# A change to a kernel

A Trainium2 kernel in raw Bass. Each change is traced through the code before it is run; then its result is given, and at the end why.

## The kernel

This version passes the check below. Parts that the changes do not touch are left out, as marked.

~~~python
from contextlib import ExitStack
import concourse.bass as bass
from concourse import mybir
F32 = mybir.dt.float32
F32R = mybir.dt.float32r
I32 = mybir.dt.int32
ALU = mybir.AluOpType
ACT = mybir.ActivationFunctionType
AX_X = mybir.AxisListType.X
P = 128
BATCH, SEQ, FEAT = 32, 32, 512
TOK = BATCH * SEQ
HEADS, HD = 32, 128
INNER = HEADS * HD
KC = FEAT // P
G = TOK // P
BPG = P // SEQ
HALF = TOK // 2
QUAD = 4
NQ = HEADS // QUAD
NCOND, NLORA, RANK = 16, 16, 32
# ... lines 22 to 30 left out
PI_F32 = 3.1415925
LN2_HI, LN2_LO = 0.693359375, -2.12194440e-4
# ... lines 33 to 39 stand in the diff
            return scope.enter_context(nc.sbuf_tensor(name, shape, dt))
        def sem(name):
            return ctx.enter_context(nc.semaphore(name))
        def overlay(*lots):
            made = []
            for n, lot in enumerate(lots):
                scope = ctx if n == len(lots) - 1 else ExitStack()
                made.append([sb(name, shape, dt, scope) for name, shape, dt in lot])
                if scope is not ctx:
                    scope.close()
            return made
        psum = ctx.enter_context(nc.psum_tensor("psum", [P, 8 * 512], F32))
        def bank(n, width=512):
# ... lines 53 to 59 stand in the diff
        var_k = sb("var_k", [P, G, 32])
        var_q = sb("var_q", [P, G])
        row_max = sb("row_max", [P, QUAD * G])
        row_sum = sb("row_sum", [P, QUAD * G])
# ... lines 64 to 70 stand in the diff
            return params[:, PARAM[name], :]
# ... lines 72 to 108 stand in the diff
        small = sb("small", [P, 16, 32])
        SM = {n: i for i, n in enumerate("log_dt dt ea xr th den rden thx ex t0 t1 er ei nr ni t2".split())}
        SM["cr2"], SM["ci2"] = SM["xr"], SM["th"]
        def sm(name, lo=0, hi=P):
            return small[lo:hi, SM[name], :]
# ... lines 114 to 120 stand in the diff
        mixw_mm, mixw_ok = sem("mixw_mm"), sem("mixw_ok")
        mix_mm, mixhi_ok, mixlo_ok = sem("mix_mm"), sem("mixhi_ok"), sem("mixlo_ok")
        gqk_ok = sem("gqk_ok")
        w_in = [sem("w_in0"), sem("w_in1")]
        whi_ok, wlo_ok = sem("whi_ok"), sem("wlo_ok")
        q_mm, k_mm, s_mm = sem("q_mm"), sem("k_mm"), sem("s_mm")
        q_sq, k_sq, q_ok, k_ok, s_ok, sum_ok = (sem(n) for n in ("q_sq", "k_sq", "q_ok", "k_ok", "s_ok", "sum_ok"))
        ssm, ang_ok, fn_ok, tab_ok = (sem(n) for n in ("ssm", "ang_ok", "fn_ok", "tab_ok"))
        kern_mm, kern_ok, kern_d, kpad_out = sem("kern_mm"), sem("kern_ok"), sem("kern_d"), sem("kpad_out")
        vk_mm, vq_mm, var_ok, std_ok, norm = (sem(n) for n in ("vk_mm", "vq_mm", "var_ok", "std_ok", "norm"))
        bo_in, acc_set = sem("bo_in"), sem("acc_set")
        wv_in, wo_in = sem("wv_in"), sem("wo_in")
        wvhi_ok, wvlo_ok, wohi_ok, wolo_ok = sem("wvhi_ok"), sem("wvlo_ok"), sem("wohi_ok"), sem("wolo_ok")
# ... lines 134 to 144 stand in the diff
        x_rows = x.rearrange("(g p) f -> p g f", p=P)
        out_rows = out.rearrange("(g p) f -> g p f", p=P)
# ... lines 147 to 149 left out
        def every_partition(ap, n, parts=P):
            return bass.AP(ap.tensor, 0, [[0, parts], [1, n]])
        def repeat(ap, axis, n):
            dims = [list(d) for d in ap.ap]
            dims.insert(axis, [0, n])
            return bass.AP(ap.tensor, ap.offset, dims)
        def backwards(ap):
            dims = [list(d) for d in ap.ap]
# ... lines 158 to 162 left out
        def quadrant(b):
            return slice(32 * b, 32 * b + 32)
        block = ctx.enter_context(nc.Block())
        @block.sync
        def _(sp):
            def load_x(n):
                sp.dma_start(x_nat[:, 2 * n:2 * n + 2, :], x_rows[:, 2 * n:2 * n + 2, :]).then_inc(x_in[n], 16)
            load_x(0)
            load_x(1)
            def load_qk(h, slot):
                for m in range(2):
                    sp.dma_start(w_raw[:, slot, m], wqk_cols[m][:, :, bass.ds(h * HD, HD)]).then_inc(w_in[slot], 16)
            load_qk(0, 0)
# ... lines 176 to 181 stand in the diff
                    load_qk(i * 2 + j, j)
            def load_v(t):
# ... lines 184 to 190 stand in the diff
            sp.dma_start(kpad[:, P:].rearrange("h (a c) -> a h c", a=CA), k_sb[:]).then_inc(kpad_out, 16)
            with sp.Fori(1, NQ) as t:
                sp.wait_ge(wvlo_ok, t)
                load_v(t)
                sp.wait_ge(wolo_ok, t)
                load_o(t)
            sp.wait_ge(kpad_out, 32)
# ... lines 198 to 218 stand in the diff
            for n in range(2):
                sp.wait_ge(out_dma[n], 16 * G // 2)
        @block.gpsimd
        def _(pool):
            gp = nc.gpsimd
# ... lines 224 to 237 stand in the diff
                             pattern=[[-1, P]], channel_multiplier=1).then_inc(const_ok, 1)
            pool.wait_ge(c_in, 16)
            for part in range(2):
                src = prm_nat[:, 9, :].rearrange("h (n two) -> h n two", two=2)[:, :, part]
                gp.tensor_copy(prm_nat[:, 7 + part, :].rearrange("h (d n) -> h d n", d=2),
# ... lines 243 to 249 stand in the diff
                ins.then_inc(ssm, 1)
                pool.wait_ge(ssm, count[0])
            gp.iota(lidx[:], [[P, KC]], base=0, channel_multiplier=1, allow_small_or_imprecise_dtypes=True)
            step(gp.tensor_copy(len_f[:], len_i[:]))
# ... lines 254 to 263 stand in the diff
            gp.iota(mult[:, 32:64], [[0, 2], [32, 16]], base=0, channel_multiplier=0, allow_small_or_imprecise_dtypes=True)
            gp.memset(mult[:, 64:66], 1.0)
# ... lines 266 to 350 left out
            gp.tensor_tensor(ang[:, 32:48, :], ang[:, 32:48, :], ang[:, 48:64, :], ALU.add).then_inc(tab_ok, 1)
            gp.memset(kzero[:], 0.0).then_inc(kern_d, 1)
            pool.wait_ge(kern_ok, 1)
            gp.tensor_tensor(k_sb[0:1, :, 0], k_sb[0:1, :, 0], d_row[:, :], ALU.add).then_inc(kern_d, 1)
            pool.wait_ge(bo_in, 16)
            for g in range(G):
                gp.tensor_tensor(backwards(acc[:, g, :].rearrange("p (c n) -> p c n", n=P)),
                                 x_nat[:, g, :].rearrange("p (c n) -> p c n", n=P),
# ... lines 359 to 381 stand in the diff
            for n in range(2):
                last = mm(bank(n), onehot[:].rearrange("n q b -> n (q b)"), cond_nat[:, 512 * n:512 * n + 512],
# ... lines 384 to 438 left out
            def value_group(t, g, free=True):
                if free:
                    pe.wait_ge(v_ok, t * G + (g - 1))
                product3(bank(g % 2),
                         [(mix_hi[:, c, P * g:P * g + P], mix_lo[:, c, P * g:P * g + P],
                           wv_hi[:, c, :], wv_lo[:, c, :]) for c in range(KC)]).then_inc(v_mm, 1)
            def attend(t, first=False):
# ... lines 446 to 452 stand in the diff
                        last = mm(bank(2 + u % 4)[:, P * (g % 4):P * (g % 4) + P],
                                  v_sb[:, g, HD * h:HD * h + HD], p_blocks[:, h, g, :], start=True, stop=True)
                    last.then_inc(pv_mm, 1)
            def project_group(t, g, free=True):
                if free:
                    pe.wait_ge(acc_ok, t * 8 + (g - 1))
                tok = slice(P * g, P * g + P)
                product3(bank(6 + g % 2),
                         [(attn_hi[:, h, tok], attn_lo[:, h, tok], wo_hi[:, h, :], wo_lo[:, h, :])
                          for h in range(QUAD)]).then_inc(wo_mm, 1)
            def project(t, first=False):
                pe.wait_ge(wolo_ok, t + 1)
# ... lines 465 to 483 left out
            pe.wait_ge(s_ok, HEADS)
# ... lines 485 to 488 left out
            project(0, first=True)
            with pe.Fori(1, NQ - 1) as t:
                attend(t)
                pe.wait_ge(wvlo_ok, t + 2)
                for g in range(G):
# ... lines 494 to 507 stand in the diff
                    pe.wait_ge(x2p_ok, g - 3)
                for c in range(KC):
                    last = nc.tensor.transpose(bank(2 + g % 4)[:, P * c:P * c + P], acc[:, g, P * c:P * c + P],
# ... lines 511 to 548 stand in the diff
                    if u >= 2:
                        pe.wait_ge(y_ok, u - 1)
                    if s == 0:
                        pe.wait_ge(toep_in0, 16)
                    if s == 16:
                        pe.wait_ge(toep_in1, 16)
                toep = toep0 if s < 16 else toep1
                for d in range(KC):
                    last = mm(bank(2 + (s // 4) % 2)[:, P * (s % 4) + 32 * d:P * (s % 4) + P],
                              toep[:, s % 16, P * d:P * d + P], x2p[:, s, 0:KC - d, :],
                              start=(d == 0), stop=(d == KC - 1), skip_group_check=True)
                if s % 4 == 3:
                    last.then_inc(conv_mm, 1)
            def down(g):
# ... lines 563 to 593 stand in the diff
            spacer = act.alloc_register("spacer")
            def here(index):
# ... lines 596 to 599 left out
            act.dma_start(cond_i[:], every_partition(cond_idx, BATCH, NCOND)).then_inc(cond_in, 16)
            act.dma_start(cond_nat[:], cond_w.rearrange("n c d -> n (c d)")).then_inc(cond_in, 16)
            act.dma_start(prm_nat[:, 9, :], ssm_c.rearrange("h n two -> h (n two)")).then_inc(c_in, 16)
            for n, v in enumerate((bq, bk, gq, gk, bv)):
                act.dma_start(prm_nat[:, n, :], v.rearrange("(h d) -> h d", d=HD)).then_inc(prm_in, 16)
            for n, v in ((5, log_a), (6, a_im)):
                for k in range(2):
# ... lines 607 to 613 stand in the diff
                    last = sc.activation(w_hi[:, slot, m].rearrange("p c n -> p (c n)"),
                                         w_raw[:, slot, m].rearrange("p c n -> p (c n)"), ACT.Copy)
# ... lines 616 to 618 left out
            for g in range(G):
                act.wait_ge(mix_mm, g + 1)
                sc.activation(mix_hi[:, :, P * g:P * g + P],
                              bank(2 + g % 6).rearrange("p (c t) -> p c t", c=KC), ACT.Copy).then_inc(mixhi_ok, 1)
            act.wait_ge(prm_mm, 1)
            sc.activation(params[:].rearrange("p n h -> p (n h)"), bank(1, 288), ACT.Copy).then_inc(prm_ok, 1)
            def head(h, slot, first=False, last_head=False, w_count=None):
                if not last_head:
                    act.wait_ge(w_in[1 - slot], w_count)
                    if not first:
                        act.wait_ge(k_mm, h * 2)
                    split_hi(h + 1, 1 - slot)
                for n in range(2):
                    tok = slice(HALF * n, HALF * n + HALF)
                    act.wait_ge(q_mm, h * 2 + n + 1)
                    if n == 0 and not (isinstance(h, int) and h < 2):
                        act.wait_ge(sum_ok, h * 2 - 2)
                    at = here(h)
                    sc.activation(sq[:, slot, 0, tok], bank(n), ACT.Square,
                                  bias=params[:, PARAM["bq"], bass.ds(at, 1)]).then_inc(q_sq, 1)
                for n in range(2):
                    tok = slice(HALF * n, HALF * n + HALF)
                    act.wait_ge(k_mm, h * 2 + n + 1)
                    at = here(h)
                    sc.activation(sq[:, slot, 1, tok], bank(2 + n), ACT.Square,
                                  bias=params[:, PARAM["bk"], bass.ds(at, 1)]).then_inc(k_sq, 1)
                    if n == 0 and not (isinstance(h, int) and h < 2):
                        act.wait_ge(s_mm, h - 1)
                    at = here(h)
                    sc.activation(qk_sb[:, slot, 1, tok], bank(2 + n), ACT.Identity,
                                  bias=params[:, PARAM["bk"], bass.ds(at, 1)]).then_inc(k_ok, 1)
# ... lines 650 to 657 left out
            sc.activation(sm("thx"), sm("xr"), ACT.Tanh, scale=0.5).then_inc(fn_ok, 1)
            sc.activation(ang[:], ang[:], ACT.Sin).then_inc(fn_ok, 1)
            heads(12, HEADS // 2 - 1)
            head(HEADS - 2, 0, w_count=16 * HEADS)
            act.wait_ge(kern_mm, 1)
            act.wait_ge(kern_d, 1)
# ... lines 664 to 669 stand in the diff
            def value_out(t, g):
                act.wait_ge(v_mm, t * G + (g + 1))
                sc.activation(v_sb[:, g, :], bank(g % 2), ACT.Copy).then_inc(v_ok, 1)
# ... lines 673 to 681 stand in the diff
                                  bias=params[:, PARAM["bv"], bass.ds(at, 1)]).then_inc(ahi_ok, 1)
            def split_o(t):
                act.wait_ge(wo_in, t * 16 + 16)
                sc.activation(chunks_backwards(wo_hi), wo_raw[:].rearrange("p h (c n) -> p (h c) n", n=P),
                              ACT.Copy).then_inc(wohi_ok, 1)
            def split_v(t):
                act.wait_ge(wv_in, t * 16 + 16)
                act.wait_ge(v_mm, t * G)
                sc.activation(wv_hi[:].rearrange("p c n -> p (c n)"), wv_raw[:].rearrange("p c n -> p (c n)"),
                              ACT.Copy).then_inc(wvhi_ok, 1)
# ... lines 692 to 710 left out
            split_v(2)
            with act.Fori(1, NQ - 2) as t:
# ... lines 713 to 739 stand in the diff
            v.memset(mix_w[:], 0.0).then_inc(zero_ok, 1)
            dve.wait_ge(cond_in, 32)
            v.tensor_copy(cond_f[:], cond_i[:]).then_inc(condf_ok, 1)
            dve.wait_ge(condf_ok, 1)
            dve.wait_ge(sel_const, 1)
            v.tensor_scalar(onehot[:], repeat(cond_f[:], 1, BPG), cond_no[:, 0:1], None, ALU.is_equal).then_inc(hot_ok, 1)
# ... lines 746 to 766 left out
            def extract(h):
                dve.wait_ge(s_mm, h + 1)
                dst = scores[:].rearrange("p h g k -> p (h g k)")[:, bass.ds(h * (G * 32), G * 32)]
                for b in range(BPG):
                    src = bank(4, 1024)[quadrant(b), :].rearrange("p (g k) -> p g k", g=G)[:, :, quadrant(b)]
                    last = v.tensor_copy(dst[quadrant(b), :].rearrange("p (g k) -> p g k", g=G), src)
                last.then_inc(s_ok, 1)
            def head(h, slot, first=False, last_head=False):
                if not last_head:
                    if not first:
                        dve.wait_ge(k_mm, h * 2)
                    split_lo(h + 1, 1 - slot)
                for n in range(2):
                    tok = slice(HALF * n, HALF * n + HALF)
                    dve.wait_ge(q_sq, h * 2 + n + 1)
                    if n == 0 and not (isinstance(h, int) and h < 2):
                        dve.wait_ge(s_mm, h - 1)
                    v.tensor_scalar(qk_sb[:, slot, 0, tok], bank(n), params[:, PARAM["bq"], bass.ds(h, 1)],
                                    gqk[:, bass.ds(h, 1)], ALU.add, ALU.mult).then_inc(q_ok, 1)
# ... lines 786 to 792 stand in the diff
                        dve.wait_ge(done, h * 2 + 2)
                    if not first:
                        dve.wait_ge(sum_ok, h * 2 + (m - 1))
# ... lines 796 to 806 stand in the diff
                    dve.wait_ge(wvhi_ok, t + 1)
                for c in parts:
# ... lines 809 to 814 stand in the diff
            for b in range(BPG):
                src = bank(6, 1024)[quadrant(b), :].rearrange("p (g k) -> p g k", g=G)[:, :, quadrant(b)]
                v.tensor_scalar(var_k[quadrant(b)], src, 1.0 / INNER, RMS_EPS, ALU.mult, ALU.add).then_inc(var_ok, 1)
            dve.wait_ge(vq_mm, 1)
            v.tensor_scalar(var_q[:], bank(2, G), 1.0 / INNER, RMS_EPS, ALU.mult, ALU.add).then_inc(var_ok, 1)
# ... lines 820 to 838 left out
            def soft_max(t):
                src = scores[:].rearrange("p h g k -> p (h g k)")[:, bass.ds(t * (QUAD * G * 32), QUAD * G * 32)]
# ... lines 841 to 847 left out
            def soft_norm(t):
                dve.wait_ge(e_ok, t + 1)
                v.tensor_reduce(row_sum[:], flat(sm_e), AX_X, ALU.add).then_inc(soft, 1)
# ... lines 851 to 853 left out
                v.tensor_tensor(flat(sm_e), flat(sm_e), repeat(row_inv[:], 2, 32), ALU.mult).then_inc(soft, 1)
                dve.wait_ge(soft, t * 6 + 6)
                dve.wait_ge(pv_mm, t * 8) if not isinstance(t, int) or t > 0 else None
                for b in range(BPG):
                    last = v.transpose(p_blocks[quadrant(b), :, :, quadrant(b)].rearrange("p h g q -> p (h g) q"),
                                       sm_e[quadrant(b)].rearrange("p h g k -> p (h g) k"))
                last.then_inc(p_ok, 1)
            soft_max(0)
# ... lines 862 to 870 stand in the diff
                                           params[:, PARAM["bv"], bass.ds(t * QUAD + h, 1)],
                                           attn_hi[:, h, tok].bitcast(F32), ALU.add, ALU.subtract).then_inc(alo_ok, 1)
            def split_o(t):
                dve.wait_ge(wohi_ok, t + 1)
                v.tensor_tensor(chunks_backwards(wo_lo), wo_raw[:].rearrange("p h (c n) -> p (h c) n", n=P),
                                chunks_backwards(wo_hi).bitcast(F32), ALU.subtract).then_inc(wolo_ok, 1)
            def accumulate(t, groups, first=False):
                for g in groups:
                    dve.wait_ge(wo_mm, t * 8 + (g + 1))
                    if not first:
                        dve.wait_ge(acc_ok, t * 8 + (g - 7))
                    v.tensor_tensor(acc[:, g, :], bank(6 + g % 2), acc[:, g, :], ALU.add).then_inc(acc_ok, 1)
            def quad(t, first=False, split=True):
# ... lines 884 to 888 left out
                for c in range(KC):
                    if split:
                        split_v(t + 2, (c,))
                    accumulate(t, (3 + c,), first)
                accumulate(t, (7,), first)
            dve.wait_ge(acc_set, G)
            quad(0, first=True)
# ... lines 896 to 921 stand in the diff
                    dve.wait_ge(out_mm, g - 1)
                v.tensor_copy(ax[0:2 * RANK, g % 2, :], bank(4 + g % 2)[0:2 * RANK, 0:P]).then_inc(ax_ok, 1)
            down_out(0)
            for g in range(G):
                if g + 1 < G:
                    down_out(g + 1)
                dve.wait_ge(out_mm, g + 1)
                if g >= 2:
                    dve.wait_ge(out_dma[g % 2], 16 * (g // 2))
                v.tensor_tensor(o_stage[:, g % 2, :].rearrange("p (c n) -> p c n", n=P),
                                bank(6 + g % 2).rearrange("p (c n) -> p c n", n=P),
                                backwards(acc[:, g, :].rearrange("p (c n) -> p c n", n=P)), ALU.add).then_inc(out_ok, 1)
# ... lines 934 to 946 left out
def kernel(**inputs):
# ... lines 948 to 951 left out
    arrays, args = {}, {}
# ... lines 953 to 958 stand in the diff
    result = run_bass_kernel_spmd(nc, [arrays], core_ids=[0])
    return result.results[0]["out_dram"].reshape(BATCH, SEQ, FEAT)
~~~

## The check

Each version is built for the chip and then run in the instruction-level simulator with its race detector on. The run must end, and the outputs must be finite and agree with the reference within bounds. A version can fail by a data race, a semaphore race, a deadlock, NaN or inf, wrong values, a read of memory that it has not written, or a refusal by the build. The simulator fills memory that was never written with NaN and refuses most reads of bytes that still belong to an earlier tile.

## Change 1, to the kernel above

~~~diff
--- before.py
+++ after.py
@@ -33,7 +33,7 @@
 EXP_COEFFS = [1 / 5040, 1 / 720, 1 / 120, 1 / 24, 1 / 6, 1 / 2, 1.0, 1.0]
 def build_program(nc, x, cond_idx, lengths, cond_w, wq, bq, wk, bk, wv, bv, wo, bo, gq, gk,
                   log_dt, ssm_c, log_a, a_im, ssm_d, gate, ffn_w, ffn_b, lora_a, lora_b,
-                  lora_as, lora_bs, kpad, out):
+                  lora_as, lora_bs, kpad, a_scr, b_scr, bs_scr, out):
     ctx = ExitStack()
     with ctx:
         def sb(name, shape, dt=F32, scope=ctx):
@@ -53,7 +53,6 @@
             return psum[:, n * 512:n * 512 + width]
         ident = sb("ident", [P, P])
         ones = sb("ones", [P, P])
-        delta32 = sb("delta32", [P, 32])
         params = sb("params", [P, 9, 32])
         gqk = sb("gqk", [P, HEADS])
         inv_norm = sb("inv_norm", [P, G, 32])
@@ -64,7 +63,6 @@
         row_inv = sb("row_inv", [P, QUAD * G])
         lidx = sb("lidx", [P, KC])
         mask = sb("mask", [P, KC, BATCH])
-        gate_p = sb("gate_p", [P, 4, G])
         d_row = sb("d_row", [1, 32])
         PARAM = dict(bq=0, bk=1, gq=2, gk=3, bv=4, log_a=5, a_im=6, c_re=7, c_im=8)
         def param(name):
@@ -72,37 +70,44 @@
         (toep1,), (mix_hi, mix_lo) = overlay(
             [("toep1", [P, 16, 512], F32)],
             [("mix_hi", [P, KC, TOK], F32R), ("mix_lo", [P, KC, TOK], F32R)])
-        (mix_w, mix_t, cond_nat, cond_i, cond_f, cond_no, onehot, prm_nat, delta, len_i, len_f, gate_b), (toep0,), (scores,) = overlay(
+        (mix_w, mix_t, cond_nat, cond_i, cond_f, cond_no, onehot, prm_nat, len_i, len_f), (toep0,), (scores,) = overlay(
             [("mix_w", [P, G, P], F32), ("mix_t", [P, 32, BATCH], F32), ("cond_nat", [NCOND, 32 * 32], F32),
              ("cond_i", [NCOND, BATCH], I32), ("cond_f", [NCOND, BATCH], F32), ("cond_no", [NCOND, 1], F32),
              ("onehot", [NCOND, BPG, BATCH], F32),
-             ("prm_nat", [32, 10, P], F32), ("delta", [P, BPG, 32], F32),
-             ("len_i", [P, BATCH], I32), ("len_f", [P, BATCH], F32), ("gate_b", [P, G, NLORA], F32)],
+             ("prm_nat", [32, 10, P], F32),
+             ("len_i", [P, BATCH], I32), ("len_f", [P, BATCH], F32)],
             [("toep0", [P, 16, 512], F32)],
             [("scores", [P, HEADS, G, 32], F32)])
         (ang, expo, mult, quarter), (acc,) = overlay(
             [("ang", [P, 67, 32], F32), ("expo", [P, 48, 32], F32), ("mult", [P, 67], F32),
              ("quarter", [P, 67], F32)],
             [("acc", [P, G, FEAT], F32)])
-        (turns, prod), (k_sb, kzero, bo_rows), (gate_sel,), (sm_s, sm_e) = overlay(
+        (turns, prod), (k_sb, kzero, bo_rows), (o_stage,), (sm_s, sm_e) = overlay(
             [("turns", [P, 32, 32], F32), ("prod", [P, 32, 32], F32)],
             [("k_sb", [CA, 32, CL], F32), ("kzero", [32, P], F32), ("bo_rows", [P, FEAT], F32)],
-            [("gate_sel", [P, 4, G, RANK], F32)],
+            [("o_stage", [P, 2, FEAT], F32)],
             [("sm_s", [P, QUAD, G, 32], F32), ("sm_e", [P, QUAD, G, 32], F32)])
-        (lb_nat,), (wv_raw,) = overlay([("lb_nat", [P, KC, NLORA * RANK], F32)], [("wv_raw", [P, KC, 512], F32)])
-        (la_nat,), (wv_hi,) = overlay([("la_nat", [P, 4, FEAT], F32)], [("wv_hi", [P, KC, 512], F32R)])
-        (ffn_sb,), (wv_lo,) = overlay([("ffn_sb", [P, KC, FEAT], F32)], [("wv_lo", [P, KC, 512], F32R)])
-        wo_raw = sb("wo_raw", [P, QUAD, FEAT])
+        (lb_nat,), (ffn_raw,), (wv_raw,) = overlay([("lb_nat", [P, KC, NLORA, RANK], F32)],
+            [("ffn_raw", [P, KC, FEAT], F32)], [("wv_raw", [P, KC, 512], F32)])
+        (la_t,), (b_out,), (ffn_hi,), (wv_hi,) = overlay([("la_t", [P, KC, NLORA, RANK], F32)],
+            [("b_out", [P, G, KC, 32], F32)], [("ffn_hi", [P, KC, FEAT], F32R)], [("wv_hi", [P, KC, 512], F32R)])
+        (la_nat,), (a_sum, b_sum), (ffn_lo,), (wv_lo,) = overlay([("la_nat", [P, KC, NLORA, 32], F32)],
+            [("a_sum", [P, KC, G, RANK], F32), ("b_sum", [P, G, KC, RANK], F32)],
+            [("ffn_lo", [P, KC, FEAT], F32R)], [("wv_lo", [P, KC, 512], F32R)])
+        (gated, gate_b, las_nat, las_t, lbs_nat, lbs_t), (a_all, ax), (wo_raw,) = overlay(
+            [("gated", [P, KC * G * RANK], F32), ("gate_b", [P, G, NLORA], F32), ("las_nat", [P, KC, 32], F32),
+             ("las_t", [P, KC, RANK], F32), ("lbs_nat", [P, KC, RANK], F32), ("lbs_t", [P, KC, 32], F32)],
+            [("a_all", [P, KC, 1 + G, RANK], F32), ("ax", [2 * RANK + 1, 2, P], F32)],
+            [("wo_raw", [P, QUAD, FEAT], F32)])
         ((w_hi, w_lo, sq, qk_sb, x_nat, sumsq, w_raw),
-         (x2p, y_t, lora_a_t, lora_b_t, b_eff, b_t, ax, o_stage, las_nat, lbs_nat),
+         (x2p, y_t, y_hi, y_lo, b_all),
          (v_sb, p_blocks, attn_hi, attn_lo, wo_hi, wo_lo)) = overlay(
             [("w_hi", [P, 2, 2, KC, HD], F32R), ("w_lo", [P, 2, 2, KC, HD], F32R),
              ("sq", [P, 2, 2, TOK], F32), ("qk_sb", [P, 2, 2, TOK], F32), ("x_nat", [P, G, FEAT], F32),
              ("sumsq", [P, 2, TOK], F32), ("w_raw", [P, 2, 2, KC, HD], F32)],
             [("x2p", [P, SEQ, KC, BATCH], F32), ("y_t", [P, KC, BATCH, SEQ], F32),
-             ("lora_a_t", [P, KC, G, 2 * RANK], F32), ("lora_b_t", [2 * RANK + 1, G, FEAT], F32),
-             ("b_eff", [P, 2, FEAT], F32), ("b_t", [P, 4, FEAT], F32), ("ax", [2 * RANK + 1, 2, P], F32),
-             ("o_stage", [P, 2, FEAT], F32), ("las_nat", [RANK, FEAT], F32), ("lbs_nat", [P, KC, RANK], F32)],
+             ("y_hi", [P, KC, BATCH, SEQ], F32R), ("y_lo", [P, KC, BATCH, SEQ], F32R),
+             ("b_all", [2 * RANK + 1, G, FEAT], F32)],
             [("v_sb", [P, G, 512], F32), ("p_blocks", [P, QUAD, G, P], F32),
              ("attn_hi", [P, QUAD, TOK], F32R), ("attn_lo", [P, QUAD, TOK], F32R),
              ("wo_hi", [P, QUAD, FEAT], F32R), ("wo_lo", [P, QUAD, FEAT], F32R)])
@@ -114,7 +119,7 @@
         x_in = [sem(f"x_in{n}") for n in range(4)]
         cond_in, prm_in, c_in, misc_in = sem("cond_in"), sem("prm_in"), sem("c_in"), sem("misc_in")
         c_dup = sem("c_dup")
-        const_ok, sel_const, delta_ok = sem("const_ok"), sem("sel_const"), sem("delta_ok")
+        const_ok, sel_const = sem("const_ok"), sem("sel_const")
         condf_ok, hot_ok, mixt_ok = sem("condf_ok"), sem("hot_ok"), sem("mixt_ok")
         zero_ok, sumsq_set = sem("zero_ok"), sem("sumsq_set")
         prm_mm, prm_ok = sem("prm_mm"), sem("prm_ok")
@@ -134,11 +139,10 @@
         v_mm, v_ok, pv_mm, ahi_ok, alo_ok = (sem(n) for n in ("v_mm", "v_ok", "pv_mm", "ahi_ok", "alo_ok"))
         wo_mm, acc_ok = sem("wo_mm"), sem("acc_ok")
         blocks_zero, soft, e_ok, p_ok = sem("blocks_zero"), sem("soft"), sem("e_ok"), sem("p_ok")
-        toep_in0, toep_in1, lb_in, la_in, ffn_in, sh_in = (sem(n) for n in ("toep_in0", "toep_in1", "lb_in", "la_in", "ffn_in", "sh_in"))
-        bias_in, xt_mm = sem("bias_in"), sem("xt_mm")
-        gatep_ok, gsel_ok, mask_ok = sem("gatep_ok"), sem("gsel_ok"), sem("mask_ok")
-        x2p_ok, bt_mm, bt_ok, sh_mm, sh_ok = (sem(n) for n in ("x2p_ok", "bt_mm", "bt_ok", "sh_mm", "sh_ok"))
-        ae_mm, ae_ok, be_mm, be_ok, be_in = (sem(n) for n in ("ae_mm", "ae_ok", "be_mm", "be_ok", "be_in"))
+        toep_in0, toep_in1, ffn_in, bias_in = (sem(n) for n in ("toep_in0", "toep_in1", "ffn_in", "bias_in"))
+        la_in, lora_in, lora_tr, lora, b_turned, lora_out = (sem(n) for n in ("la_in", "lora_in", "lora_tr", "lora", "b_turned", "lora_out"))
+        a_in, b_in, fhi_ok, flo_ok, yhi_ok, ylo_ok = (sem(n) for n in ("a_in", "b_in", "fhi_ok", "flo_ok", "yhi_ok", "ylo_ok"))
+        mask_ok, x2p_ok, xt_mm = sem("mask_ok"), sem("x2p_ok"), sem("xt_mm")
         conv_mm, y_ok, ax_one, ax_mm, ax_ok = (sem(n) for n in ("conv_mm", "y_ok", "ax_one", "ax_mm", "ax_ok"))
         out_mm, out_ok = sem("out_mm"), sem("out_ok")
         out_dma = [sem("out_dma0"), sem("out_dma1")]
@@ -176,6 +180,15 @@
             load_x(2)
             load_x(3)
             load_qk(1, 1)
+            sp.dma_start(gate_b[:].rearrange("p b n -> p (b n)"), every_partition(gate, G * NLORA)).then_inc(lora_in, 16)
+            sp.dma_start(lbs_nat[:], lora_bs.rearrange("(c p) r -> p c r", p=P)).then_inc(lora_in, 16)
+            for c in range(KC):
+                sp.dma_start(lb_nat[:, c], lora_b.rearrange("n (c p) r -> c p n r", p=P)[c]).then_inc(lora_in, 16)
+            for q in range(4):
+                sp.dma_start(las_nat[quadrant(q)], lora_as.rearrange("r (c q f) -> q r c f", q=4, f=32)[q]).then_inc(la_in, 16)
+                for c in range(KC):
+                    cols = slice(P * c + 32 * q, P * c + 32 * q + 32)
+                    sp.dma_start(la_nat[quadrant(q), c], lora_a[:, :, cols].rearrange("n r f -> r n f")).then_inc(la_in, 16)
             with sp.Fori(1, HEADS // 2) as i:
                 for j in range(2):
                     sp.wait_ge(wlo_ok, i * 2 + (j - 1))
@@ -184,7 +197,18 @@
                 sp.dma_start(wv_raw[:], wv_cols[:, :, bass.ds(t * 512, 512)]).then_inc(wv_in, 16)
             def load_o(t):
                 sp.dma_start(wo_raw[:], wo_rows[:, bass.ds(t * QUAD, QUAD), :]).then_inc(wo_in, 16)
+            sp.wait_ge(lora, 4 * (NLORA - 1) + 2)
+            sp.wait_ge(lora_tr, 3)
             load_v(0)
+            sp.dma_start(a_scr[:, :, 1:, :].rearrange("p c g r -> p c (g r)"),
+                         a_sum[:].rearrange("p c g r -> p c (g r)")).then_inc(lora_out, 16)
+            sp.dma_start(a_scr[:, :, 0, :], las_t[:]).then_inc(lora_out, 16)
+            sp.wait_ge(b_turned, 1)
+            for q in range(4):
+                sp.dma_start(b_scr.rearrange("r g (c q o) -> q r (g c) o", q=4, o=32)[q],
+                             b_out[quadrant(q)].rearrange("r g c o -> r (g c) o")).then_inc(lora_out, 16)
+                sp.dma_start(bs_scr.rearrange("r (c q o) -> q r c o", q=4, o=32)[q], lbs_t[quadrant(q)]).then_inc(lora_out, 16)
+            sp.wait_ge(lora_out, 16 * 10)
             load_o(0)
             sp.wait_ge(kern_d, 2)
             sp.dma_start(kpad[:, 0:P], kzero[:, :]).then_inc(kpad_out, 16)
@@ -198,21 +222,16 @@
             sp.wait_ge(soft, 6 * (NQ - 1) + 1)
             sp.dma_start(toep0[:], bass.AP(kpad.tensor, 1, [[1, P], [PADL, 16], [1, 512]])).then_inc(toep_in0, 16)
             sp.wait_ge(wvlo_ok, NQ)
-            for c in range(KC):
-                sp.dma_start(lb_nat[:, c, :].rearrange("p (n r) -> p n r", n=NLORA),
-                             lora_b.rearrange("n (c p) r -> c p n r", p=P)[c]).then_inc(lb_in, 16)
+            sp.dma_start(ffn_raw[:], ffn_w.rearrange("(c p) n -> p c n", p=P)).then_inc(ffn_in, 16)
             sp.wait_ge(v_mm, G * NQ)
-            sp.dma_start(la_nat[:], lora_a.rearrange("(k j) r i -> (j r) k i", j=4)).then_inc(la_in, 16)
             sp.dma_start(toep1[:], bass.AP(kpad.tensor, 16 * PADL + 1, [[1, P], [PADL, 16], [1, 512]])).then_inc(toep_in1, 16)
-            sp.dma_start(ffn_sb[:], ffn_w.rearrange("(c p) n -> p c n", p=P)).then_inc(ffn_in, 16)
+            sp.wait_ge(wolo_ok, NQ)
+            sp.dma_start(a_all[:].rearrange("p c g r -> p (c g r)"), a_scr.rearrange("p c g r -> p (c g r)")).then_inc(a_in, 16)
             sp.wait_ge(wo_mm, G * NQ)
-            sp.dma_start(las_nat[:], lora_as).then_inc(sh_in, 16)
-            sp.dma_start(lbs_nat[:], lora_bs.rearrange("(c p) r -> p c r", p=P)).then_inc(sh_in, 16)
-            for g in range(G):
-                sp.dma_start(lora_b_t[2 * RANK:2 * RANK + 1, g, :], every_partition(ffn_b, FEAT, 1)).then_inc(bias_in, 16)
-            sp.wait_ge(be_ok, 2)
-            for g in range(G):
-                sp.dma_start(lora_b_t[RANK:2 * RANK, g, :], b_eff[quadrant(g % 4), g // 4, :]).then_inc(be_in, 16)
+            sp.dma_start(b_all[0:RANK], bass.AP(bs_scr.tensor, 0, [[FEAT, RANK], [0, G], [1, FEAT]])).then_inc(b_in, 16)
+            sp.dma_start(b_all[RANK:2 * RANK].rearrange("r g o -> r (g o)"),
+                         b_scr.rearrange("r g o -> r (g o)")).then_inc(b_in, 16)
+            sp.dma_start(b_all[2 * RANK:2 * RANK + 1], bass.AP(ffn_b.tensor, 0, [[0, 1], [0, G], [1, FEAT]])).then_inc(bias_in, 16)
             for g in range(G):
                 sp.wait_ge(out_ok, g + 1)
                 sp.dma_start(out_rows[g], o_stage[:, g % 2, :]).then_inc(out_dma[g % 2], 16)
@@ -224,14 +243,6 @@
             gp.iota(cond_no[:], [[0, 1]], base=0, channel_multiplier=1,
                     allow_small_or_imprecise_dtypes=True).then_inc(sel_const, 1)
             pool.wait_ge(sel_const, 1)
-            gp.memset(delta[:], 0.0).then_inc(delta_ok, 1)
-            pool.wait_ge(delta_ok, 1)
-            gp.affine_select(out=delta[:], in_=delta[:], compare_op=ALU.not_equal, fill=1.0, base=0,
-                             pattern=[[-32, 4], [-1, 32]], channel_multiplier=1).then_inc(delta_ok, 1)
-            pool.wait_ge(delta_ok, 2)
-            gp.tensor_tensor(delta[:, 0:2, :], delta[:, 0:2, :], delta[:, 2:4, :], ALU.add).then_inc(delta_ok, 1)
-            pool.wait_ge(delta_ok, 3)
-            gp.tensor_tensor(delta32[:], delta[:, 0, :], delta[:, 1, :], ALU.add).then_inc(delta_ok, 1)
             gp.memset(ident[:], 0.0).then_inc(const_ok, 1)
             pool.wait_ge(const_ok, 1)
             gp.affine_select(out=ident[:], in_=ident[:], compare_op=ALU.not_equal, fill=1.0, base=0,
@@ -243,7 +254,7 @@
                                repeat(src, 1, 2)).then_inc(c_dup, 1)
             gp.memset(ones[:], 1.0).then_inc(const_ok, 1)
             gp.memset(sumsq[:], 0.0).then_inc(sumsq_set, 1)
-            pool.wait_ge(misc_in, 64)
+            pool.wait_ge(misc_in, 48)
             count = [0]
             def step(ins):
                 count[0] += 1
@@ -254,10 +265,6 @@
             for c in range(KC):
                 last = gp.tensor_scalar(mask[:, c, :], len_f[:], lidx[:, c:c + 1], None, ALU.is_gt)
             last.then_inc(mask_ok, 1)
-            for j in range(4):
-                gp.tensor_copy(gate_p[quadrant(j), :, :],
-                               gate_b[quadrant(j), :, j::4].rearrange("p b k -> p k b")).then_inc(gatep_ok, 1)
-                pool.wait_ge(gatep_ok, j + 1)
             pool.wait_ge(prm_ok, 1)
             gp.tensor_tensor(gqk[:], param("gq"), param("gk"), ALU.mult).then_inc(gqk_ok, 1)
             gp.iota(mult[:, 0:32], [[1, 32]], base=0, channel_multiplier=0, allow_small_or_imprecise_dtypes=True)
@@ -359,23 +366,17 @@
                                  bo_rows[:].rearrange("p (c n) -> p c n", n=P), ALU.add).then_inc(acc_set, 1)
             pool.wait_ge(sum_ok, 2 * HEADS)
             gp.memset(p_blocks[:], 0.0).then_inc(blocks_zero, 1)
-            pool.wait_ge(p_ok, NQ)
-            for c in range(4):
-                last = gp.tensor_tensor(gate_sel[:, c, :, :], repeat(gate_p[:, c, :], 2, RANK),
-                                        repeat(delta32[:], 1, G), ALU.mult)
-            last.then_inc(gsel_ok, 1)
-            pool.wait_ge(gsel_ok, 1)
-            pool.wait_ge(wo_mm, G * NQ)
+            pool.wait_ge(wolo_ok, NQ)
             gp.memset(ax[2 * RANK:2 * RANK + 1, :, :], 1.0).then_inc(ax_one, 1)
         @block.tensor
         def _(pe):
             mm = nc.tensor.matmul
-            def product3(out, terms):
+            def product3(out, terms, close=True):
                 last = None
                 for n, (lh, ll, rh, rl) in enumerate(terms):
                     mm(out, lh, rh, start=(n == 0), stop=False)
                     mm(out, lh, rl, start=False, stop=False)
-                    last = mm(out, ll, rh, start=False, stop=(n == len(terms) - 1))
+                    last = mm(out, ll, rh, start=False, stop=(close and n == len(terms) - 1))
                 return last
             pe.wait_ge(cond_in, 32)
             pe.wait_ge(hot_ok, 1)
@@ -446,7 +447,7 @@
                 pe.wait_ge(p_ok, t + 1)
                 pe.wait_ge(v_ok, t * G + G)
                 for u in range(8):
-                    h, half = u // 2, u % 2
+                    h, half = u % QUAD, u // QUAD
                     if not (first and u < 4):
                         pe.wait_ge(alo_ok, t * 8 + (u - 3))
                     for g in range(4 * half, 4 * half + 4):
@@ -494,14 +495,6 @@
                     value_group(t + 1, g)
                 project(t)
             attend(NQ - 1)
-            pe.wait_ge(gsel_ok, 1)
-            pe.wait_ge(la_in, 16)
-            pe.wait_ge(v_ok, G * NQ)
-            for c in range(KC):
-                for k in range(4):
-                    last = mm(bank(c // 2)[:, 256 * (c % 2):256 * (c % 2) + 256],
-                              la_nat[:, k, P * c:P * c + P], gate_sel[:, k, :, :], start=(k == 0), stop=(k == 3))
-            last.then_inc(ae_mm, 1)
             def transpose_x2(g):
                 pe.wait_ge(acc_ok, 8 * (NQ - 1) + g + 1)
                 if g >= 4:
@@ -511,38 +504,15 @@
                                                ident[:, :])
                 last.then_inc(xt_mm, 1)
             pe.wait_ge(wolo_ok, NQ)
-            pe.wait_ge(alo_ok, 8 * NQ)
-            for g in range(G):
+            for g in range(G):
+                if g % 4 == 0:
+                    pe.wait_ge(alo_ok, 8 * (NQ - 1) + 4 + g)
                 project_group(NQ - 1, g)
                 if g >= 2:
                     transpose_x2(g - 2)
-            def transpose_b(c):
-                for o in range(KC):
-                    last = nc.tensor.transpose(bank((6, 7, 2, 3)[c])[:, P * o:P * o + P],
-                                               lb_nat[:, o, P * c:P * c + P], ident[:, :])
-                last.then_inc(bt_mm, 1)
-            pe.wait_ge(lb_in, 64)
             transpose_x2(6)
-            pe.wait_ge(acc_ok, 8 * NQ)
-            transpose_b(0)
-            transpose_b(1)
             transpose_x2(7)
-            pe.wait_ge(x2p_ok, 6)
-            transpose_b(2)
-            transpose_b(3)
-            pe.wait_ge(sh_in, 32)
-            pe.wait_ge(x2p_ok, 8)
-            for c in range(KC):
-                nc.tensor.transpose(bank(4)[:, RANK * c:RANK * c + RANK], las_nat[:, P * c:P * c + P],
-                                    ident[0:RANK, 0:RANK])
-            for o in range(KC):
-                last = nc.tensor.transpose(bank(5)[0:RANK, P * o:P * o + P], lbs_nat[:, o, :], ident[:, :])
-            last.then_inc(sh_mm, 1)
-            pe.wait_ge(bt_ok, 4)
-            for n in range(2):
-                for k in range(4):
-                    last = mm(bank(6 + n), gate_sel[:, k, 4 * n:4 * n + 4, :], b_t[:, k, :], start=(k == 0), stop=(k == 3))
-            last.then_inc(be_mm, 1)
+            pe.wait_ge(x2p_ok, G)
             for s in range(SEQ):
                 if s % 4 == 0:
                     u = s // 4
@@ -563,31 +533,32 @@
                 if g >= 2:
                     pe.wait_ge(ax_ok, g - 1)
                 for c in range(KC):
-                    last = mm(bank(4 + g % 2)[0:2 * RANK, 0:P], lora_a_t[:, c, g, :],
+                    last = mm(bank(4 + g % 2)[0:2 * RANK, 0:P], a_all[:, c, 0:g + 2:g + 1, :],
                               y_t[:, c, BPG * g:BPG * g + BPG, :], start=(c == 0), stop=(c == KC - 1))
                 last.then_inc(ax_mm, 1)
             pe.wait_ge(y_ok, 8)
-            pe.wait_ge(ae_ok, KC)
-            pe.wait_ge(sh_ok, KC + 1)
+            pe.wait_ge(a_in, 16)
             down(0)
-            pe.wait_ge(ffn_in, 16)
-            pe.wait_ge(be_ok, 2)
+            down(1)
+            pe.wait_ge(yhi_ok, 8)
+            pe.wait_ge(ylo_ok, 8)
+            pe.wait_ge(fhi_ok, 1)
+            pe.wait_ge(flo_ok, 1)
             for g in range(G):
                 o = bank(6 + g % 2)
                 if g >= 2:
                     pe.wait_ge(out_ok, g - 1)
-                for c in range(KC):
-                    mm(o, y_t[:, c, BPG * g:BPG * g + BPG, :], ffn_sb[:, c, :], start=(c == 0), stop=False,
-                       skip_group_check=True)
-                if g + 1 < G:
-                    down(g + 1)
+                batches = slice(BPG * g, BPG * g + BPG)
+                product3(o, [(y_hi[:, c, batches, :], y_lo[:, c, batches, :], ffn_hi[:, c, :], ffn_lo[:, c, :])
+                             for c in range(KC)], close=False)
                 pe.wait_ge(ax_ok, g + 1)
                 if g == 0:
                     pe.wait_ge(ax_one, 1)
-                    pe.wait_ge(bias_in, 16 * G)
-                    pe.wait_ge(be_in, 16 * G)
-                mm(o, ax[:, g % 2, :], lora_b_t[:, g, :], start=False, stop=True,
-                   skip_group_check=True).then_inc(out_mm, 1)
+                    pe.wait_ge(bias_in, 16)
+                    pe.wait_ge(b_in, 32)
+                mm(o, ax[:, g % 2, :], b_all[:, g, :], start=False, stop=True).then_inc(out_mm, 1)
+                if g + 2 < G:
+                    down(g + 2)
         @block.scalar
         def _(act):
             sc = nc.scalar
@@ -607,7 +578,6 @@
                     act.dma_start(prm_nat[:, n, NSTATE * k:NSTATE * k + NSTATE], v).then_inc(prm_in, 16)
             act.dma_start(small[:, SM["log_dt"], :], every_partition(log_dt, 32)).then_inc(misc_in, 16)
             act.dma_start(len_i[:], every_partition(lengths, BATCH)).then_inc(misc_in, 16)
-            act.dma_start(gate_b[:].rearrange("p b n -> p (b n)"), every_partition(gate, G * NLORA)).then_inc(misc_in, 16)
             act.dma_start(d_row[:], every_partition(ssm_d, 32, 1)).then_inc(misc_in, 16)
             def split_hi(h, slot):
                 for m in range(2):
@@ -664,6 +634,7 @@
             sc.activation(k_sb[:].rearrange("a h c -> a (h c)"), bank(6, 1024)[0:CA, :], ACT.Copy).then_inc(kern_ok, 1)
             act.dma_start(bo_rows[:], every_partition(bo, FEAT)).then_inc(bo_in, 16)
             act.wait_ge(wv_in, 16)
+            act.wait_ge(lora_out, 16 * 10)
             sc.activation(wv_hi[:].rearrange("p c n -> p (c n)"), wv_raw[:].rearrange("p c n -> p (c n)"),
                           ACT.Copy).then_inc(wvhi_ok, 1)
             head(HEADS - 1, 1, last_head=True)
@@ -673,9 +644,9 @@
             def exp_scores(t):
                 act.wait_ge(soft, t * 6 + 3)
                 sc.activation(sm_e[:], sm_s[:], ACT.Exp).then_inc(e_ok, 1)
-            def attn_out(t):
-                for u in range(8):
-                    h, half = u // 2, u % 2
+            def attn_out(t, units=range(8)):
+                for u in units:
+                    h, half = u % QUAD, u // QUAD
                     act.wait_ge(pv_mm, t * 8 + (u + 1))
                     at = here(t * QUAD + h)
                     sc.activation(attn_hi[:, h, HALF * half:HALF * half + HALF], bank(2 + u % 4), ACT.Identity,
@@ -713,27 +684,23 @@
                 quad(t)
                 split_v(t + 2)
             quad(NQ - 2)
-            attn_out(NQ - 1)
+            attn_out(NQ - 1, range(4))
             split_o(NQ - 1)
+            attn_out(NQ - 1, range(4, 8))
             def x2_out(g):
                 act.wait_ge(xt_mm, g + 1)
                 sc.activation(x2p[:, :, :, BPG * g:BPG * g + BPG].rearrange("p s c b -> p c b s"),
                               bank(2 + g % 4).rearrange("p (c b s) -> p c b s", c=KC, b=BPG), ACT.Copy).then_inc(x2p_ok, 1)
-            def b_out(c):
-                act.wait_ge(bt_mm, c + 1)
-                sc.activation(b_t[:, c, :], bank((6, 7, 2, 3)[c]), ACT.Copy).then_inc(bt_ok, 1)
-            for g in range(G - 1):
+            for g in range(G):
                 x2_out(g)
-            b_out(0)
-            b_out(1)
-            x2_out(G - 1)
-            b_out(2)
-            b_out(3)
-            act.wait_ge(sh_mm, 1)
-            for c in range(KC):
-                sc.activation(lora_a_t[:, c, :, 0:RANK], repeat(bank(4)[:, RANK * c:RANK * c + RANK], 1, G),
-                              ACT.Copy).then_inc(sh_ok, 1)
-            sc.activation(lora_b_t[0:RANK, :, :], repeat(bank(5)[0:RANK, :], 1, G), ACT.Copy).then_inc(sh_ok, 1)
+            act.wait_ge(ffn_in, 16)
+            act.wait_ge(v_mm, G * NQ)
+            sc.activation(ffn_hi[:].rearrange("p c n -> p (c n)"), ffn_raw[:].rearrange("p c n -> p (c n)"),
+                          ACT.Copy).then_inc(fhi_ok, 1)
+            for u in range(8):
+                act.wait_ge(y_ok, u + 1)
+                part = slice(4 * u, 4 * u + 4)
+                sc.activation(y_hi[:, :, :, part], y_t[:, :, :, part], ACT.Copy).then_inc(yhi_ok, 1)
         @block.vector
         def _(dve):
             v = nc.vector
@@ -786,7 +753,6 @@
                     if n == 0 and not first:
                         if isinstance(h, int) and h == 1:
                             dve.wait_ge(mask_ok, 1)
-                            dve.wait_ge(gatep_ok, 4)
                         extract(h - 1)
                 for m, done in enumerate((q_sq, k_sq)):
                     if m == 1:
@@ -796,11 +762,41 @@
                     v.tensor_tensor(sumsq[:, m, :], sumsq[:, m, :], sq[:, slot, m, :], ALU.add).then_inc(sum_ok, 1)
             dve.wait_ge(gqk_ok, 1)
             dve.wait_ge(sumsq_set, 1)
+            def mix_lora(n, which, first=False):
+                gates = gate_b[:, :, bass.ds(n, 1)].rearrange("p g n -> p (g n)")
+                if which == 0:
+                    weights = repeat(la_t[:, :, bass.ds(n, 1), :].rearrange("p c n r -> p c (n r)"), 2, G)
+                    gates = repeat(repeat(gates, 2, RANK), 1, KC)
+                    total, dims = a_sum[:], dict(x=KC, y=G)
+                else:
+                    weights = repeat(lb_nat[:, :, bass.ds(n, 1), :].rearrange("p c n r -> p c (n r)"), 1, G)
+                    gates = repeat(repeat(gates, 2, RANK), 2, KC)
+                    total, dims = b_sum[:], dict(x=G, y=KC)
+                term = total if first else gated[:].rearrange("p (x y r) -> p x y r", **dims)
+                v.tensor_tensor(term, weights, gates, ALU.mult).then_inc(lora, 1)
+                if not first:
+                    dve.wait_ge(lora, n * 4 + (2 * which - 1))
+                    v.tensor_tensor(total, total, term, ALU.add).then_inc(lora, 1)
             head(0, 0, first=True)
             head(1, 1)
-            with dve.Fori(1, HEADS // 2 - 1) as i:
+            dve.wait_ge(la_in, 16 * 20)
+            v.transpose(la_t[:].rearrange("p c n r -> p (c n) r"), la_nat[:].rearrange("p c n f -> p (c n) f")).then_inc(lora_tr, 1)
+            v.transpose(las_t[:], las_nat[:]).then_inc(lora_tr, 1)
+            dve.wait_ge(lora_in, 16 * 6)
+            v.transpose(lbs_t[:], lbs_nat[:]).then_inc(lora_tr, 1)
+            dve.wait_ge(lora_tr, 1)
+            mix_lora(0, 0, first=True)
+            mix_lora(0, 1, first=True)
+            with dve.Fori(1, HEADS // 2 - 2) as i:
                 for j in range(2):
                     head(i * 2 + j, j)
+                    mix_lora(i, j)
+            for j in range(2):
+                head(HEADS - 4 + j, j)
+                mix_lora(NLORA - 2 + j, 0)
+                mix_lora(NLORA - 2 + j, 1)
+            dve.wait_ge(lora, 4 * (NLORA - 1) + 2)
+            v.transpose(b_out[:].rearrange("p g c o -> p (g c) o"), b_sum[:].rearrange("p g c r -> p (g c) r")).then_inc(b_turned, 1)
             head(HEADS - 2, 0)
             def split_v(t, parts=(0, 1, 2, 3)):
                 if 0 in parts:
@@ -809,6 +805,7 @@
                     last = v.tensor_tensor(wv_lo[:, c, :], wv_raw[:, c, :], wv_hi[:, c, :].bitcast(F32), ALU.subtract)
                 if KC - 1 in parts:
                     last.then_inc(wvlo_ok, 1)
+            dve.wait_ge(lora_out, 16 * 10)
             split_v(0)
             head(HEADS - 1, 1, last_head=True)
             dve.wait_ge(vk_mm, 1)
@@ -862,9 +859,9 @@
             dve.wait_ge(blocks_zero, 1)
             soft_norm(0)
             split_v(1)
-            def attn_out(t):
-                for u in range(8):
-                    h, half = u // 2, u % 2
+            def attn_out(t, units=range(8)):
+                for u in units:
+                    h, half = u % QUAD, u // QUAD
                     tok = slice(HALF * half, HALF * half + HALF)
                     dve.wait_ge(ahi_ok, t * 8 + (u + 1))
                     v.scalar_tensor_tensor(attn_lo[:, h, tok], bank(2 + u % 4),
@@ -896,26 +893,27 @@
             with dve.Fori(1, NQ - 2) as t:
                 quad(t)
             quad(NQ - 2, split=False)
-            attn_out(NQ - 1)
+            attn_out(NQ - 1, range(4))
             split_o(NQ - 1)
+            attn_out(NQ - 1, range(4, 8))
             accumulate(NQ - 1, range(8))
-            dve.wait_ge(ae_mm, 1)
-            dve.wait_ge(wo_mm, G * NQ)
-            for c in range(KC):
-                v.tensor_copy(lora_a_t[:, c, :, RANK:2 * RANK],
-                              bank(c // 2)[:, 256 * (c % 2):256 * (c % 2) + 256]
-                              .rearrange("p (g r) -> p g r", g=G)).then_inc(ae_ok, 1)
-            dve.wait_ge(be_mm, 1)
-            for n in range(2):
-                v.tensor_copy(b_eff[:, n, :], bank(6 + n)).then_inc(be_ok, 1)
+            dve.wait_ge(fhi_ok, 1)
+            v.tensor_tensor(ffn_lo[:].rearrange("p c n -> p (c n)"), ffn_raw[:].rearrange("p c n -> p (c n)"),
+                            ffn_hi[:].rearrange("p c n -> p (c n)").bitcast(F32), ALU.subtract).then_inc(flo_ok, 1)
             dve.wait_ge(mask_ok, 1)
+            def y_low(u):
+                dve.wait_ge(yhi_ok, u + 1)
+                part = slice(4 * u, 4 * u + 4)
+                v.tensor_tensor(y_lo[:, :, :, part], y_t[:, :, :, part], y_hi[:, :, :, part].bitcast(F32),
+                                ALU.subtract).then_inc(ylo_ok, 1)
             for u in range(8):
                 dve.wait_ge(conv_mm, u + 1)
-                for c in range(KC):
-                    src = bank(2 + u % 2).rearrange("p (s c b) -> p s c b", s=4, c=KC)[:, :, c, :]
-                    last = v.tensor_tensor(y_t[:, c, :, 4 * u:4 * u + 4].rearrange("p b s -> p s b"), src,
-                                           repeat(mask[:, c, :], 1, 4), ALU.mult)
-                last.then_inc(y_ok, 1)
+                v.tensor_tensor(y_t[:, :, :, 4 * u:4 * u + 4].rearrange("p c b s -> p s c b"),
+                                bank(2 + u % 2).rearrange("p (s c b) -> p s c b", s=4, c=KC),
+                                repeat(mask[:], 1, 4), ALU.mult).then_inc(y_ok, 1)
+                if u > 0:
+                    y_low(u - 1)
+            y_low(7)
             def down_out(g):
                 dve.wait_ge(ax_mm, g + 1)
                 if g >= 2:
@@ -953,6 +951,8 @@
     for name, key, shape, dt in _INS:
         arrays[f"in_{name}"] = np.ascontiguousarray(inputs[key]).reshape(shape)
         args[name] = nc.dram_tensor(f"in_{name}", shape, dt, kind="ExternalInput").ap()
+    for name, shape in (("a_scr", (P, KC, 1 + G, RANK)), ("b_scr", (RANK, G, FEAT)), ("bs_scr", (RANK, FEAT))):
+        args[name] = nc.dram_tensor(f"{name}_dram", shape, F32, kind="Internal").ap()
     args["kpad"] = nc.dram_tensor("kpad_dram", (SEQ, PADL), F32, kind="Internal").ap()
     args["out"] = nc.dram_tensor("out_dram", (TOK, FEAT), F32, kind="ExternalOutput").ap()
     build_program(nc, **args)
~~~

### Trace

1. Hunks in order.
   - Arguments add `a_scr`, `b_scr`, `bs_scr`.
   - `delta32` and `gate_p` go.
   - The overlays are redrawn for the `wv_raw`, `wv_hi`, `wv_lo`, `wo_raw`, `sm_s` and 80 KiB regions.
   - Semaphores: `lora*`, `b_turned`, `a_in`, `b_in`, `fhi/flo/yhi/ylo_ok` arrive, and fourteen or so go.
   - SP gets early LoRA loads, scratch stores and new tail loads.
   - Pool loses delta, `gate_p` and `gate_sel`; `misc_in` drops to 48; `ax` gets an earlier memset.
   - PE gets a new unit order `h = u % QUAD`, no LoRA setup, a product3 FFN, and `down` two ahead.
   - ACT and DVE get a split last `attn_out`, hi/lo splits of y and ffn, and `mix_lora`.
   - DRAM scratch is declared.

2. Overlay sizes per partition. Earlier lots close their scope, so the last lot must be the largest.
   - `wv_raw` region: 8, 8, 8 KiB.
   - `wv_hi` region: 8, 4, 8, 8 KiB.
   - `wv_lo` region: 8, 4+4, 8, 8 KiB.
   - `wo_raw` region: `gated` 4096 B plus five tiles of 512 B is 6656 B; `a_all` 4608 + `ax` 1024 is 5632 B; `wo_raw` is 8192 B.
   - Big region: 8+8+16+16+16+8+8 = 80; 5×16 = 80; 16×4+8+8 = 80 KiB.
   - `o_stage` is 4 KiB under `sm_s`+`sm_e` at 8.

   Nothing spills past its last lot, and the persistent tiles shrink.

3. DMA counts.
   - `lora_in`: gate, lbs and 4 of lb make 6, and DVE waits `16 * 6`.
   - `la_in`: 4×(1+4) = 20, waited as `16 * 20`.
   - `lora_out`: 1+1+4×2 = 10, waited as `16 * 10`.
   - `misc_in`: log_dt, lengths and ssm_d make 48.
   - `b_in` is 2 (32), `bias_in` 1, `a_in` 1.

   Every wait here is for the full total.

4. The `lora` count. The first two mixes give 2. For n=1, which=0, the multiply gives 3 and the wait is 4−1=3; the add gives 4. For which=1 the multiply gives 5, the wait is 5, and the add gives 6. In general n ends at 4n+2. `Fori(1, 14)` covers n=1..13 beside heads 2..27, ending at 54. Heads 28 and 29 carry n=14 and 15, ending at 62. The waits on `4 * (NLORA - 1) + 2` are for 62. Is the accumulated total read stale? The add's wait covers its own multiply, and any earlier add came before that increment on DVE's in-order queue. In the tail, a multiply overwrites `gated` just after an add reads it. ACT/DVE are strict FIFO, and the skill's DVE page says the next op starts after the pipe drains; the only hazard there is write after read, so this closes.

5. Could `a_sum`/`b_sum` overwrite `la_nat` too early? The transpose reading it increments `lora_tr`, and `dve.wait_ge(lora_tr, 1)` stands before `mix_lora(0, 0, first=True)`. `b_out` over `la_t` follows the wait for 62. `load_v(0)` over `lb_nat` follows 62. ACT's `wv_hi` over `b_out` and DVE's `split_v(0)` over `a_sum` both wait `lora_out` 160. `load_o(0)` over `las_t`/`lbs_t` waits 160 too, and `gated` is dead by 62.

6. Values. `la_nat[32q+r, c, n, f]` = A[n, r, 128c+32q+f]. The 32×32 block transpose gives `la_t[32q+f, c, n, r]`, so the partition is the feature inside chunk c, as `down` needs. `b_out[32q+r, g, c, o]` = `b_sum[32q+o, g, c, r]`, and the store goes to feature 128c+32q+o. The (g c) merge has strides 512 and 128 with c of 4, so it is regular. `lbs_t` goes the same way. `0:g+2:g+1` picks {0, g+1}: 0,1 at g=0; 0,4 at g=3; 0,8 at g=7. The shared half comes first, matching `b_all[0:RANK]` from `bs_scr`.

7. Operand shapes. For which=0, weights are [P,4,8(step 0),32] and gates [P,4(0),8,32(0)]; for which=1, [P,8(0),4,32] and [P,8,4(0),32(0)]. Three free dims is what the skill's `s3s3d3_tt` layout holds. The y mask product, [P,4,4,32], fits also, with only one PSUM input. Does `"p g n -> p (g n)"` with n of size 1 and g step 16 merge? It is one regular dim of step 16 mathematically; how the builder treats it is not shown. `repeat` passes a register offset through `ap.offset`; that too is builder behaviour left open.

8. Does the lost `gatep_ok` wait expose `scores`? `gate_b` no longer lives there, and `delta` is gone. `len_i`/`len_f` are covered by `mask_ok` before `extract(0)`, since the last mask op carries the increment.

9. Deadlock around head 30. SP's wait for 62 needs only DVE through head 29, whose weights SP loaded in its loop. `b_turned` precedes `head(HEADS - 2, 0)`, so SP reaches 160. ACT's and DVE's waits on 160 depend on nothing after them. SP's `load_o(0)` and kpad stores come later and hold nobody up here.

10. Unit order. PE, ACT and DVE all use `u % QUAD`, `u // QUAD` and bank `2+u%4`. In the last quad, units 0–3 fill tokens 0–511 of all four heads. PE waits `alo_ok` 60 at g=0 and 64 at g=4, matching columns below 512 and above. The wait inside `project` stands in left-out lines; project groups of earlier quads rest on it.

11. Does `transpose_x2(0)` at g=2 write bank 2 while unit 4 is still read there, before the wait for 64? It waits `acc_ok` 57, and DVE's accumulate(7) comes after its `attn_out(NQ - 1, range(4, 8))`, which itself waits for ACT's `ahi_ok`. So banks 2–5 are drained. The moved `split_o` rewrites `wo_hi` after `pv_mm` 57–60, which PE issues after project(6); matmuls complete in program order, so that closes. PE's `wolo_ok` 8 needs only ACT and DVE units 0–3, while attend's unit 7 waits `alo_ok` 60. No cycle.

12. Tail memory.
   - `a_all` and `ax` wait `wolo_ok` 8, and `split_o` on DVE had waited `wohi_ok`, so both reads of `wo_raw` are done.
   - `b_all` over `wo_hi`/`wo_lo` waits `wo_mm` 64.
   - `ffn_raw` waits `wvlo_ok` 8; `ffn_hi` waits `ffn_in` and `v_mm` 64; `ffn_lo` waits `fhi_ok`.
   - `x2p` over `v_sb` follows `xt_mm`, after every attend. `y_t` over `p_blocks` follows `conv_mm`.
   - `y_hi`/`y_lo` over `attn_hi`/`attn_lo` follow `y_ok` and `yhi_ok`, after all projections.
   - `o_stage` over `sm_s` follows the last exponential, since soft_norm waited `e_ok`.

13. The y pipeline. At u=0 DVE writes y_ok 1. At u=1 it writes y_ok 2, then waits yhi_ok 1, which needs only y_ok 1. At u=7 it waits yhi_ok 7, and `y_low(7)` waits 8. ACT reaches this loop after x2_out(7) and `ffn_hi`; DVE's wait on `fhi_ok` comes after all accumulates, which feed the transposes. PE's conv u≥2 waits y_ok u−1. Conv starts after `x2p_ok` 8, so banks 2 and 3 are free. No cycle.

14. Output loop. PE issues down(0), down(1), product(0), waits `ax_ok` 1, closes bank 6, then down(2) waits `ax_ok` 1. DVE runs down_out(0), down_out(1) on ax_mm 2, then out_mm 1. At g=1, down_out(2) needs ax_mm 3 and out_mm 1. At g=6 PE issues down(7); at g=7 none. Banks 4/5 are rewritten only after `ax_ok`, banks 6/7 after `out_ok` g−1. Each FFN group is started by product3's first matmul and closed by the bias/LoRA matmul; no other matmul starts in that bank between, so by the skill's PSUM rule on `first_mm` the bits survive. Its F32R operands are written as F32R by ACT and DVE.

15. Weighing. No fault was found. The riskiest new access is `transpose_x2(0)` into bank 2 beside the split `attn_out`, closed by `pe.wait_ge(acc_ok, 8 * (NQ - 1) + g + 1)`. Left over are builder questions on the dynamic `gates` view and the left-out lines. The forecast is a pass.

Verdict before the run: it passes the check (chance of passing: 83 in 100).

### Result

The version was refused by the build.

~~~text
AssertionError: matmul: the stationary operand (lhsT) lowers to [[1152, 128], [64, 2], [1, 32]], which must be a [K, M] pattern with exactly one free dimension (got 3 dims including the partition dim); slice or rearrange lhsT so its free dims merge (the compiler back end: "RHS AP can only have one free dimension")
  line 958, in kernel: build_program(nc, **args)
  line 371, in build_program: @block.tensor
  line 542, in _: down(1)
  line 536, in down: last = mm(bank(4 + g % 2)[0:2 * RANK, 0:P], a_all[:, c, 0:g + 2:g + 1, :],
~~~

## Why change 1 failed

Another version passed the same check. Against the failing version (the hunks that bear on the fault; 3 others are left out):

~~~diff
--- before.py
+++ after.py
@@ -82,10 +82,10 @@
             [("ang", [P, 67, 32], F32), ("expo", [P, 48, 32], F32), ("mult", [P, 67], F32),
              ("quarter", [P, 67], F32)],
             [("acc", [P, G, FEAT], F32)])
-        (turns, prod), (k_sb, kzero, bo_rows), (o_stage,), (sm_s, sm_e) = overlay(
+        (turns, prod), (k_sb, kzero, bo_rows), (o_stage, ax), (sm_s, sm_e) = overlay(
             [("turns", [P, 32, 32], F32), ("prod", [P, 32, 32], F32)],
             [("k_sb", [CA, 32, CL], F32), ("kzero", [32, P], F32), ("bo_rows", [P, FEAT], F32)],
-            [("o_stage", [P, 2, FEAT], F32)],
+            [("o_stage", [P, 2, FEAT], F32), ("ax", [2 * RANK + 1, 2, P], F32)],
             [("sm_s", [P, QUAD, G, 32], F32), ("sm_e", [P, QUAD, G, 32], F32)])
         (lb_nat,), (ffn_raw,), (wv_raw,) = overlay([("lb_nat", [P, KC, NLORA, RANK], F32)],
             [("ffn_raw", [P, KC, FEAT], F32)], [("wv_raw", [P, KC, 512], F32)])
@@ -94,10 +94,10 @@
         (la_nat,), (a_sum, b_sum), (ffn_lo,), (wv_lo,) = overlay([("la_nat", [P, KC, NLORA, 32], F32)],
             [("a_sum", [P, KC, G, RANK], F32), ("b_sum", [P, G, KC, RANK], F32)],
             [("ffn_lo", [P, KC, FEAT], F32R)], [("wv_lo", [P, KC, 512], F32R)])
-        (gated, gate_b, las_nat, las_t, lbs_nat, lbs_t), (a_all, ax), (wo_raw,) = overlay(
+        (gated, gate_b, las_nat, las_t, lbs_nat, lbs_t), (a_all,), (wo_raw,) = overlay(
             [("gated", [P, KC * G * RANK], F32), ("gate_b", [P, G, NLORA], F32), ("las_nat", [P, KC, 32], F32),
              ("las_t", [P, KC, RANK], F32), ("lbs_nat", [P, KC, RANK], F32), ("lbs_t", [P, KC, 32], F32)],
-            [("a_all", [P, KC, 1 + G, RANK], F32), ("ax", [2 * RANK + 1, 2, P], F32)],
+            [("a_all", [P, KC, G, 2 * RANK], F32)],
             [("wo_raw", [P, QUAD, FEAT], F32)])
         ((w_hi, w_lo, sq, qk_sb, x_nat, sumsq, w_raw),
          (x2p, y_t, y_hi, y_lo, b_all),
@@ -200,15 +200,16 @@
             sp.wait_ge(lora, 4 * (NLORA - 1) + 2)
             sp.wait_ge(lora_tr, 3)
             load_v(0)
-            sp.dma_start(a_scr[:, :, 1:, :].rearrange("p c g r -> p c (g r)"),
-                         a_sum[:].rearrange("p c g r -> p c (g r)")).then_inc(lora_out, 16)
-            sp.dma_start(a_scr[:, :, 0, :], las_t[:]).then_inc(lora_out, 16)
+            sp.dma_start(a_scr[:, :, :, RANK:].rearrange("p c g r -> p (c g) r"),
+                         a_sum[:].rearrange("p c g r -> p (c g) r")).then_inc(lora_out, 16)
+            for c in range(KC):
+                sp.dma_start(a_scr[:, c, :, 0:RANK], repeat(las_t[:, c, :], 1, G)).then_inc(lora_out, 16)
             sp.wait_ge(b_turned, 1)
             for q in range(4):
                 sp.dma_start(b_scr.rearrange("r g (c q o) -> q r (g c) o", q=4, o=32)[q],
                              b_out[quadrant(q)].rearrange("r g c o -> r (g c) o")).then_inc(lora_out, 16)
                 sp.dma_start(bs_scr.rearrange("r (c q o) -> q r c o", q=4, o=32)[q], lbs_t[quadrant(q)]).then_inc(lora_out, 16)
-            sp.wait_ge(lora_out, 16 * 10)
+            sp.wait_ge(lora_out, 16 * 13)
             load_o(0)
             sp.wait_ge(kern_d, 2)
             sp.dma_start(kpad[:, 0:P], kzero[:, :]).then_inc(kpad_out, 16)
@@ -366,7 +367,7 @@
                                  bo_rows[:].rearrange("p (c n) -> p c n", n=P), ALU.add).then_inc(acc_set, 1)
             pool.wait_ge(sum_ok, 2 * HEADS)
             gp.memset(p_blocks[:], 0.0).then_inc(blocks_zero, 1)
-            pool.wait_ge(wolo_ok, NQ)
+            pool.wait_ge(p_ok, NQ)
             gp.memset(ax[2 * RANK:2 * RANK + 1, :, :], 1.0).then_inc(ax_one, 1)
         @block.tensor
         def _(pe):
@@ -533,7 +534,7 @@
                 if g >= 2:
                     pe.wait_ge(ax_ok, g - 1)
                 for c in range(KC):
-                    last = mm(bank(4 + g % 2)[0:2 * RANK, 0:P], a_all[:, c, 0:g + 2:g + 1, :],
+                    last = mm(bank(4 + g % 2)[0:2 * RANK, 0:P], a_all[:, c, g, :],
                               y_t[:, c, BPG * g:BPG * g + BPG, :], start=(c == 0), stop=(c == KC - 1))
                 last.then_inc(ax_mm, 1)
             pe.wait_ge(y_ok, 8)
@@ -951,7 +954,7 @@
     for name, key, shape, dt in _INS:
         arrays[f"in_{name}"] = np.ascontiguousarray(inputs[key]).reshape(shape)
         args[name] = nc.dram_tensor(f"in_{name}", shape, dt, kind="ExternalInput").ap()
-    for name, shape in (("a_scr", (P, KC, 1 + G, RANK)), ("b_scr", (RANK, G, FEAT)), ("bs_scr", (RANK, FEAT))):
+    for name, shape in (("a_scr", (P, KC, G, 2 * RANK)), ("b_scr", (RANK, G, FEAT)), ("bs_scr", (RANK, FEAT))):
         args[name] = nc.dram_tensor(f"{name}_dram", shape, F32, kind="Internal").ap()
     args["kpad"] = nc.dram_tensor("kpad_dram", (SEQ, PADL), F32, kind="Internal").ap()
     args["out"] = nc.dram_tensor("out_dram", (TOK, FEAT), F32, kind="ExternalOutput").ap()
~~~

The stationary operand of the down projection causes the refusal: `a_all[:, c, 0:g + 2:g + 1, :]`. It selects slots 0 and g+1 of `a_all`, shaped `[P, KC, 1 + G, RANK]`. One slot is 32 elements and the partition step is 4 × 9 × 32 = 1152.

At g = 0 the slice is `0:2:1`. The slots are adjacent, so `[32, 2], [1, 32]` merges into one run of 64, and `down(0)` builds. At g = 1 the slice is `0:3:2`. The slots lie 64 elements apart while each run is 32 long, which gives the printed `[[1152, 128], [64, 2], [1, 32]]`. The two free dims cannot merge, and `down(1)` is refused.

The deciding rule comes from the message: lhsT must have "exactly one free dimension".

The repair cures this. `a_all` becomes `[P, KC, G, 2 * RANK]`, read as `a_all[:, c, g, :]`, which is 64 contiguous elements. `a_scr` takes the same shape, and the store `repeat(las_t[:, c, :], 1, G)` copies the shared half beside every group, bringing `lora_out` to 1 + 4 + 8 = 13 DMAs. The new `a_all` is 8192 bytes, the whole of `wo_raw`, so `ax` moves beside `o_stage` and its memset waits for `p_ok`.

On a chip. The build refuses this version, so no program exists and nothing reaches a chip.

The trace in hindsight. Step 6 handled the deciding operand. It wrote "`0:g+2:g+1` picks {0, g+1}" and checked only which values the slice selects. Step 7 counted dims for the DVE operands alone, so no step lowered any lhsT to steps and counts. Writing the pattern out for g = 1, with slot size 32 and slot step 64, would have shown two free dims that do not merge; g = 0 hides it because its step is 1. The other new stationary operands, such as `y_hi[:, c, batches, :]`, take four whole batches of 32 and do merge.

Step 4 was also too quick. It closed the overwrite of `gated` on the statement that the next DVE op starts after the pipe drains, though the same page warns that a next op which is not held starts earlier and that the drain is no data-visibility fence. Whether the checker objects to that pair in this version was not run.

Step 14 miscounted the end of the output loop. `down(g + 2)` runs only under `if g + 2 < G`, so `down(7)` is issued at g = 5, and neither g = 6 nor g = 7 issues one. The slip has no part in the refusal.

To carry over. When a change feeds a matmul's lhsT from a strided slice over a middle dim, write out its steps and counts for the second trip as well as the first. The free dims must merge into one, and a step of 1 at g = 0 can hide that they do not.
